# A change to a kernel

A Trainium2 kernel in raw Bass. Each change is traced through the code before it is run; then its result is given, and at the end why.

## The inputs

The reference program's inputs, by name, type and shape:

~~~text
x: float32 [8, 256, 128]
ctx_1024: float32 [8, 512, 128]
mask_1x1xSxS2_ff0: float32 [1, 1, 256, 512]
L0_xattn_Wq: float32 [128, 128]
L0_xattn_Wk: float32 [128, 128]
L0_xattn_Wv: float32 [128, 128]
L0_xattn_Wo: float32 [128, 128]
L0_ffn_gate_w: float32 [16, 128]
L0_ffn_bias_e: float32 [16]
L0_ffn_up_w: float32 [16, 64, 128]
L0_ffn_down_w: float32 [16, 128, 64]
L0_ffn_shared_up: float32 [256, 128]
L0_ffn_shared_down: float32 [128, 256]
L1_xattn_W: float32 [128, 256]
L1_xattn_b: float32 [128]
L1_ffn_w_router: float32 [128, 8]
L1_ffn_w_up: float32 [7, 128, 512]
L1_ffn_w_gate: float32 [7, 128, 512]
L1_ffn_w_down: float32 [7, 512, 128]
L1_ffn_ws_up: float32 [128, 512]
L1_ffn_ws_gate: float32 [128, 512]
L1_ffn_ws_down: float32 [512, 128]
L2_xattn_Wq: float32 [128, 128]
L2_xattn_bq: float32 [128]
L2_xattn_Aq: float32 [16, 128]
L2_xattn_Bq: float32 [128, 16]
L2_xattn_Wf: float32 [256, 128]
L2_xattn_bf: float32 [256]
L2_xattn_Af: float32 [16, 128]
L2_xattn_Bf: float32 [256, 16]
L2_xattn_Wp: float32 [128, 128]
L2_xattn_bp: float32 [128]
L2_xattn_Ap: float32 [16, 128]
L2_xattn_Bp: float32 [128, 16]
L2_ffn_gate: float32 [128, 8]
L2_ffn_experts_w1: float32 [8, 128, 512]
L2_ffn_experts_w2: float32 [8, 512, 128]
L2_ffn_experts_w3: float32 [8, 128, 512]
L3_xattn_Wq: float32 [128, 128]
L3_xattn_bq: float32 [128]
L3_xattn_Wk: float32 [128, 128]
L3_xattn_bk: float32 [128]
L3_xattn_Wv: float32 [128, 128]
L3_xattn_bv: float32 [128]
L3_xattn_Wo: float32 [128, 128]
L3_xattn_bo: float32 [128]
L3_ffn_expert_sel: float32 [64, 128]
L3_ffn_keys: float32 [64, 128, 128]
L3_ffn_values: float32 [64, 128, 128]
~~~

## The kernel

This version passes the check below. Parts that the changes do not touch are left out, as marked.

~~~python
from contextlib import ExitStack
import numpy as np
import concourse.bass as bass
from concourse import mybir
F32 = mybir.dt.float32
BF16 = mybir.dt.bfloat16
F16 = mybir.dt.float16
I32 = mybir.dt.int32
U32 = mybir.dt.uint32
ACT = mybir.ActivationFunctionType
ALU = mybir.AluOpType
AX = mybir.AxisListType
ds = bass.ds
P = 128
B = 8
TOK = 256
N = B * TOK
NT = N // P
TPB = TOK // P
CTX = 512
# ... lines 21 to 45 left out
    def __init__(self, eng, sem, base=0):
        self.eng, self.sem, self.base, self.n = eng, sem, base, 0
# ... lines 48 to 55 left out
class Core:
    def __init__(self, nc, ctx, out):
# ... lines 58 to 78 left out
        self.norm = {n: self.sem("norm_" + n) for n in ("stats", "var", "std", "by_dve", "by_act", "turned", "kept")}
# ... lines 80 to 95 left out
    def sem(self, name):
        return self.ctx.enter_context(self.nc.semaphore(name))
# ... lines 98 to 104 left out
    def sem(self, name):
        s = self.signals.enter_context(self.c.nc.semaphore(self.tag + name))
        self.sems.append(s)
        return s
# ... lines 109 to 122 left out
def need(eng, sem, n):
    if not isinstance(n, int) or n > 0:
        eng.wait_ge(sem, n)
def norm_phase(c, n):
    nc = c.nc
    stat, var, std, turned, kept = c.norm["stats"], c.norm["var"], c.norm["std"], c.norm["turned"], c.norm["kept"]
# ... lines 129 to 132 left out
    with nc.Block() as block:
# ... lines 134 to 151 left out
        def _(act):
# ... lines 153 to 158 left out
            for q in range(QUADS):
                act.wait_ge(turned, QUADS * n + q + 1)
                nc.scalar.copy(c.xnT[:, 512 * q:512 * q + 512], c.bank[q][:, :]).then_inc(kept, 1)
        @block.tensor
        def _(pe):
            for t in range(NT):
# ... lines 165 to 167 left out
                if t % 4 == 3:
                    last.then_inc(turned, 1)
# ... lines 170 to 183 left out
def attention_phase(c, layer, arg):
# ... lines 185 to 192 left out
    with Phase(c, tag) as ph:
        sb, sem = ph.sb, ph.sem
# ... lines 195 to 283 left out
        with nc.Block() as block:
# ... lines 285 to 591 left out
            def _(act):
# ... lines 593 to 616 left out
                def keep_v(b, bank=misc):
                    reach(act, proj_v, b + 1)
                    reach(act, pv_done, GROUPS * (b - 1))
                    nc.scalar.copy(V[:, b % 2, :, :, 0:D], bank[:, 0:keys].rearrange("k (t h d) -> k t h d", t=kt_n, h=H)).then_inc(full_v, 1)
                def keep_max(b, g):
                    reach(act, turned_m, 2 * b + g + 1)
                    reach(act, aug[(b - 1) % 2][g], 32 * ((b - 1) // 2 + 1))
                    nc.scalar.copy(m_rows[:, g, :], misc[:, :].bitcast(BF16)[0:2 * PARTS * 4, TOK * g:TOK * g + TOK]).then_inc(rows_m, 1)
                def keep_sums(b, g):
# ... lines 626 to 628 left out
                    nc.scalar.copy(oT[:, G % 2, :], o_bank[G % 2][:, 0:TOK]).then_inc(kept_s, 1)
# ... lines 630 to 633 left out
                def keep_o(b):
                    reach(act, turned_o, b + 1)
                    nc.scalar.copy(attnT[:, :], misc[:, 0:TOK]).then_inc(kept_o, 1)
                def keep_xT(q):
                    act.wait_ge(turned_n, q + 1)
                    nc.scalar.copy(c.xnT[:, 512 * q:512 * q + 512], x_bank[q][:, :]).then_inc(kept_n, 1)
# ... lines 640 to 664 left out
                if causal:
                    act.wait_ge(bias_row_out, 1)
                    nc.scalar.copy(bias_all[:, :], misc[:, 0:P]).then_inc(bias_kept, 1)
# ... lines 668 to 1042 left out
class Router0:
    def __init__(self, c, ph, arg):
# ... lines 1045 to 1067 left out
        self.turned, self.kept, self.copied = ph.sem("r_turned"), ph.sem("r_kept"), ph.sem("r_copied")
# ... lines 1069 to 1084 left out
    def pe_weights(self, pe):
        nc, c = self.c.nc, self.c
        pe.wait_ge(self.ready, 1)
        for t in range(NT):
            out = c.bank[6 + t // 8][:, :].bitcast(BF16)[0:PARTS * E0, P * (t % 8):P * (t % 8) + P]
            last = nc.tensor.transpose(out, self.part[:, t, :, :].rearrange("p m e -> p (m e)"), c.ident_bf[:, :])
            if t % 8 == 7:
                last.then_inc(self.turned, 1)
        pe.wait_ge(self.kept, 2)
# ... lines 1094 to 1100 left out
    def act_weights(self, act):
        nc, c = self.c.nc, self.c
        for half in range(2):
            act.wait_ge(self.turned, half + 1)
            nc.scalar.copy(self.partT[:, 1024 * half:1024 * half + 1024],
                           c.bank[6 + half][:, :].bitcast(BF16)[0:PARTS * E0, :]).then_inc(self.kept, 1)
# ... lines 1107 to 1133 left out
        before = c.const[:, BEFORE_AT:BEFORE_AT + 16].rearrange("p (g h) -> p g h", g=4).unsqueeze(1).to_broadcast([P, NT, 4, 4])
# ... lines 1135 to 1170 left out
def layer1_attention(c, arg):
    nc = c.nc
    with Phase(c, "a1_") as ph:
# ... lines 1174 to 1178 left out
        with nc.Block() as block:
# ... lines 1180 to 1197 left out
            def _(act):
                nc.scalar.mul(mean[:, :], c.ctx_sum[:, :], 1.0 / CTX).then_inc(mean_ready, 1)
                act.wait_ge(rows_out, 1)
                nc.scalar.copy(rows[:, :], c.bank[7][0:B, 0:P]).then_inc(rows_ready, 1)
# ... lines 1202 to 1223 left out
class Routes3:
    def __init__(self, c, ph, arg):
        self.c, self.arg, self.E, self.K, self.last = c, arg, E3, 4, E3 - 1
        sb, sem = ph.sb, ph.sem
# ... lines 1228 to 1239 left out
        self.before = sb("before", [P, NT + 1, E], BF16)
# ... lines 1241 to 1263 left out
        self.turned, self.kept, self.logits, self.exped = sem("r_turned"), sem("r_kept"), sem("r_logits"), sem("r_exped")
# ... lines 1265 to 1304 left out
    def pe_turn(self, pe, b):
# ... lines 1306 to 1309 left out
        last.then_inc(self.turned, 1)
    def act_keep(self, act, b):
        act.wait_ge(self.turned, b + 1)
        need(act, self.logits, b - 1)
        self.c.nc.scalar.copy(self.xT[:, b % 2, :], self.turn_bank[:, 0:TOK]).then_inc(self.kept, 1)
    def pe_logits(self, pe, b):
        nc = self.c.nc
        pe.wait_ge(self.loaded, 16)
        pe.wait_ge(self.kept, b + 1)
# ... lines 1319 to 1378 left out
        for t in range(TPB * b, TPB * b + TPB):
            for j in range(K):
                pool.indirect_dma_start(out=c.rows3[:, :], out_offset=bass.IndirectOffsetOnAxis(ap=self.pos[:, K * t + j:K * t + j + 1], axis=0),
                                        in_=c.xn[:, t, :], in_offset=None).then_inc(c.scattered, 16)
    def pe_count(self, pe):
        pe.wait_ge(self.picked, NT // TPB)
        self.c.nc.tensor.matmul(self.count_bank[:, 0:self.E], self.ones_bf[:, :], self.before[:, NT, :], start=True, stop=True).then_inc(self.counted, 1)
    def dve_table(self, dve):
        nc, c, v, chain, E, cum = self.c.nc, self.c, self.c.nc.vector, self.chain, self.E, self.cum
        dve.wait_ge(self.counted, 1)
        chain.link(v.tensor_scalar(self.tiles_i[:, :], self.count_bank[:, 0:E], float(P - 1), None, ALU.add))
        chain.link(v.tensor_scalar(self.tiles_i[:, :], self.tiles_i[:, :], 7, None, ALU.logical_shift_right))
        chain.add(v.tensor_copy(self.tiles_f[:, :], self.tiles_i[:, :]))
        chain.link(v.tensor_copy(cum[:, 0, :], self.tiles_i[:, :]))
        now, d = 0, 1
        while d < E:
            chain.add(v.tensor_copy(cum[:, 1 - now, 0:d], cum[:, now, 0:d]))
            chain.link(v.tensor_tensor(cum[:, 1 - now, d:], cum[:, now, d:], cum[:, now, 0:E - d], ALU.add))
            now, d = 1 - now, 2 * d
        self.ends = cum[:, now, :]
        part, table = c.const[:, PART_AT:PART_AT + 1], self.table_f
        chain.link(v.tensor_scalar(cum[:, 1 - now, :], cum[:, now, :], part, None, ALU.is_le))
        chain.add(v.tensor_reduce(table[:, 0:1], cum[:, 1 - now, :], AX.X, ALU.add))
        chain.link(v.tensor_tensor(cum[:, 2, :], cum[:, 1 - now, :], self.tiles_f[:, :], ALU.mult))
        chain.add(v.tensor_scalar(table[:, 1:2], table[:, 0:1], float(self.last), None, ALU.min))
        chain.link(v.tensor_reduce(table[:, 2:3], cum[:, 2, :], AX.X, ALU.add))
        chain.link(v.tensor_tensor(table[:, 2:3], part, table[:, 2:3], ALU.subtract))
        v.scalar_tensor_tensor(out=table[:, 3:4], in0=table[:, 0:1], scalar=float(REGION // P), in1=table[:, 2:3],
                               op0=ALU.mult, op1=ALU.add).then_inc(self.table_done, 1)
        chain.link(v.reciprocal(self.gate[:, :, :], self.top[:, :, 0:self.K]))
        chain.add(v.tensor_scalar(self.gate[:, :, :], self.gate[:, :, :], -1.0, None, ALU.mult))
        dve.wait_ge(self.table_in, 32)
        quarters = P // 4
        fields = c.const[0:1, FIELD_AT:FIELD_AT + 4].unsqueeze(1).to_broadcast([1, quarters, 4])
        pairs = self.first_row_f[:, :].rearrange("o (s j) -> o s j", j=2)
        chain.add(v.scalar_tensor_tensor(out=self.first_mix[:, :], in0=pairs[:, :, 1], scalar=float(TILE_FIELD), in1=pairs[:, :, 0],
                                         op0=ALU.mult, op1=ALU.add))
        chain.link(v.tensor_tensor(self.owner_mix[:, :].rearrange("o (s j) -> o s j", j=4), self.owner_row[:, :].rearrange("o (s j) -> o s j", j=4),
                                   fields, ALU.mult))
        chain.link(v.tensor_reduce(self.owner_row[:, 0:quarters], self.owner_mix[:, :].rearrange("o (s j) -> o s j", j=4), AX.X, ALU.add))
        v.tensor_copy(self.owner[:, 0:quarters], self.owner_row[:, 0:quarters])
        v.tensor_copy(self.first_pair[:, :], self.first_mix[:, :])
        chain.link(v.tensor_tensor(self.delta[:, :], self.ends, self.tiles_f[:, :], ALU.subtract))
        chain.link(v.scalar_tensor_tensor(out=self.delta[:, :], in0=self.delta[:, :], scalar=float(P), in1=self.region[:, :],
                                          op0=ALU.mult, op1=ALU.subtract))
    def dve_packed(self, dve, g):
        v, chain, K, E = self.c.nc.vector, Count(dve, self.packing), self.K, self.E
        chain.n = 4 * g
        n = NT * K // 4
        at = slice(n * g, n * g + n)
        spread = self.spread_all[:, at, :]
        chain.link(v.tensor_tensor(spread, self.hot[:, :, :, :].rearrange("p t k e -> p (t k) e")[:, at, :],
                                   self.delta[:, :].unsqueeze(1).to_broadcast([P, n, E]), ALU.mult))
        chain.link(v.tensor_reduce(self.shift_f[:, at], spread, AX.X, ALU.add))
        chain.link(v.tensor_tensor(self.shift_f[:, at], self.shift_f[:, at], self.pos_f[:, at], ALU.add))
        chain.add(v.tensor_copy(self.pos_out[:, at], self.shift_f[:, at]))
def layer3_attention(c, arg, routes):
    nc = c.nc
    KT = CTX // P
    with Phase(c, "a3_") as ph:
        sb, sem = ph.sb, ph.sem
        w = sb("w", [P, 4, P], F32)
        bias_qk = sb("bias_qk", [P, 2], F32)
        bias_q = sb("bias_q", [P, 1], F32)
        bias_vo = sb("bias_vo", [P, 2, P], F32)
        ctxT = sb("ctxT", [P, 2, CTX], F32)
        qT = sb("qT", [P, 2, TOK], F32)
        kT = sb("kT", [P, 2, CTX], F32)
        v = sb("v", [P, 2, KT, P], F32)
        neg_max = sb("neg_max", [P, 2, TPB], F32)
        total = sb("total", [P, 2, TPB], F32)
        inverse = sb("inverse", [P, 2, TPB], F32)
        prob = sb("prob", [P, 2, TPB, CTX], F32)
        probT = sb("probT", [P, KT, TOK], F32)
        headT = sb("headT", [P, TOK], F32)
        back = sb("back", [P, 8, P], F32)
        back_used, pre_step, pre_var, pre_std = sem("back_used"), sem("pre_step"), sem("pre_var"), sem("pre_std")
        pre_scaled, pre_turned, pre_kept = sem("pre_scaled"), sem("pre_turned"), sem("pre_kept")
        loaded, biased = sem("loaded"), sem("biased")
        ctx_in = [sem(f"ctx_in{p}") for p in range(2)]
# ... lines 1459 to 1465 stand in the diff
        scale = float(P) ** -0.5
        with nc.Block() as block:
            @block.sync
            def _(sp):
                sp.dma_start(w[:, :, :], arg["a3_w"]).then_inc(loaded, 16)
                sp.dma_start(bias_qk[:, :], arg["a3_bias_qk"]).then_inc(loaded, 16)
                sp.dma_start(bias_vo[:, :, :], arg["a3_bias_vo"]).then_inc(loaded, 16)
                zero_used(c, sp)
                for b in range(B):
                    need(sp, proj_k, b - 1)
                    need(sp, proj_v, b - 1)
                    sp.dma_start(ctxT[:, b % 2, :], arg["ctxT"][:, b, :]).then_inc(ctx_in[b % 2], 16)
                    if b == 1:
                        routes.load(sp)
                routes.rows_from_columns(sp)
            @block.tensor
            def _(pe):
                def project(b):
                    p = b % 2
                    pe.wait_ge(ctx_in[p], 16 * (b // 2) + 16)
                    need(pe, full_k, b)
                    need(pe, routes.exped, b - 2)
                    nc.tensor.matmul(k_bank[:, :], w[:, 1, :], ctxT[:, p, :], start=True, stop=True).then_inc(proj_k, 1)
                    need(pe, full_v, b)
                    need(pe, routes.placed, b - 3)
                    for t in range(KT):
                        last = nc.tensor.matmul(v_bank[:, P * t:P * t + P], ctxT[:, p, P * t:P * t + P], w[:, 2, :], start=True, stop=True)
                    last.then_inc(proj_v, 1)
                def project_q(b):
                    pe.wait_ge(pre_kept, b + 1)
                    nc.tensor.matmul(q_bank[:, 0:TOK], w[:, 0, :], c.xnT[:, TOK * b:TOK * b + TOK], start=True, stop=True).then_inc(proj_q, 1)
                def turn_x(b):
                    pe.wait_ge(pre_scaled, TPB * (b + 1))
                    need(pe, full_q, b)
                    need(pe, routes.kept, b - 2)
                    for t in range(TPB):
                        last = nc.tensor.transpose(q_bank[:, P * t:P * t + P], c.xn[:, TPB * b + t, :], c.ident[:, :])
                    last.then_inc(pre_turned, 1)
                def find_logits(b):
                    pe.wait_ge(full_q, b + 1)
                    pe.wait_ge(full_k, b + 1)
                    for t in range(TPB):
                        need(pe, exp_done, 2 * b + t - 1)
                        nc.tensor.matmul(l_bank[t][:, :], qT[:, b % 2, P * t:P * t + P], kT[:, b % 2, :], start=True, stop=True).then_inc(logits, 1)
# ... lines 1510 to 1521 stand in the diff
                        last = nc.tensor.matmul(o_bank[:, 0:TOK], v[:, b % 2, k, :], probT[:, k, :], start=(k == 0), stop=(k == KT - 1))
                    last.then_inc(head_out, 1)
                def project_out(b):
                    pe.wait_ge(head_kept, b + 1)
                    for t in range(TPB):
                        last = nc.tensor.matmul(o_bank[:, TOK + P * t:TOK + P * t + P], headT[:, P * t:P * t + P], w[:, 3, :],
                                                start=True, stop=True)
                    last.then_inc(out_done, 1)
                pe.wait_ge(loaded, 48)
                turn_x(0)
                project(0)
                project_q(0)
                find_logits(0)
                for b in range(B):
                    turn(b)
                    if b < B - 1:
                        project(b + 1)
                    weigh(b)
                    if b < B - 1:
                        turn_x(b + 1)
                    project_out(b)
                    if b < B - 1:
                        project_q(b + 1)
                        find_logits(b + 1)
                    if b >= 1:
                        pe.wait_ge(full_q, min(b + 2, B))
                        routes.pe_turn(pe, b - 1)
                    if b >= 2:
                        pe.wait_ge(full_v, min(b + 2, B))
                        routes.pe_rank(pe, b - 2)
                    if b >= 1:
                        pe.wait_ge(full_k, min(b + 2, B))
                        routes.pe_logits(pe, b - 1)
                routes.pe_turn(pe, B - 1)
                routes.pe_rank(pe, B - 2)
                routes.pe_logits(pe, B - 1)
                routes.pe_rank(pe, B - 1)
                routes.pe_count(pe)
            @block.scalar
            def _(act):
                def project(b):
                    act.wait_ge(proj_k, b + 1)
                    need(act, logits, 2 * b - 2)
                    nc.scalar.activation(kT[:, b % 2, :], k_bank[:, :], ACT.Identity, bias=bias_qk[:, 1:2]).then_inc(full_k, 1)
                def project_q(b):
                    act.wait_ge(proj_q, b + 1)
                    nc.scalar.activation(qT[:, b % 2, :], q_bank[:, 0:TOK], ACT.Identity, bias=bias_q[:, :], scale=scale).then_inc(full_q, 1)
                def pre_root(b):
                    at = routes.tiles(b)
                    act.wait_ge(pre_var, b + 1)
                    nc.scalar.activation(c.std[:, at], c.rstd[:, at], ACT.Sqrt).then_inc(pre_std, 1)
                def pre_keep(b):
                    act.wait_ge(pre_turned, b + 1)
                    nc.scalar.copy(c.xnT[:, TOK * b:TOK * b + TOK], q_bank[:, 0:TOK]).then_inc(pre_kept, 1)
                def exps(b):
                    for t in range(TPB):
                        act.wait_ge(max_done, 2 * b + t + 1)
                        need(act, turned, 2 * b - 3 + t)
                        need(act, inv_done, b - 1)
                        nc.scalar.activation(prob[:, b % 2, t, :], l_bank[t][:, :], ACT.Exp, bias=neg_max[:, b % 2, t:t + 1],
                                             accum_out=total[:, b % 2, t:t + 1]).then_inc(exp_done, 1)
                act.wait_ge(loaded, 48)
                nc.scalar.mul(bias_q[:, :], bias_qk[:, 0:1], scale).then_inc(biased, 1)
                act.wait_ge(biased, 1)
                pre_root(0)
                pre_keep(0)
                project(0)
                project_q(0)
# ... lines 1590 to 1595 stand in the diff
                        project(b + 1)
                    act.wait_ge(head_out, b + 1)
                    need(act, out_done, b)
                    nc.scalar.copy(headT[:, :], o_bank[:, 0:TOK]).then_inc(head_kept, 1)
                    if b < B - 1:
                        pre_keep(b + 1)
                        project_q(b + 1)
                    if b >= 1:
                        routes.act_keep(act, b - 1)
                    if b < B - 1:
                        exps(b + 1)
                    if b >= 1:
                        routes.act_exp(act, b - 1)
                    if b + 2 < B:
                        pre_root(b + 2)
                routes.act_std(act, B - 1)
                routes.act_keep(act, B - 1)
                routes.act_exp(act, B - 1)
            @block.vector
            def _(dve):
                def keep_v(b):
                    dve.wait_ge(proj_v, b + 1)
                    need(dve, head_out, b - 1)
                    nc.vector.tensor_tensor(v[:, b % 2, :, :], v_bank[:, :].rearrange("p (t d) -> p t d", t=KT),
                                            bias_vo[:, 0:1, :].to_broadcast([P, KT, P]), ALU.add).then_inc(full_v, 1)
                def maxima(b):
                    for t in range(TPB):
                        dve.wait_ge(logits, 2 * b + t + 1)
                        nc.vector.tensor_reduce(neg_max[:, b % 2, t:t + 1], l_bank[t][:, :], AX.X, ALU.max, negate=True).then_inc(max_done, 1)
                pre = Count(dve, pre_step)
                def combine(b):
                    for n in range(2 * TPB * b, 2 * TPB * (b + 1)):
                        dve.wait_ge(c.back_in[n % 8], 16 * ((NT + n) // 8 + 1))
                        xs = c.x[:, TPB + n // 2, :]
                        if n % 2:
                            dve.wait_ge(back_used, n)
                        nc.vector.scalar_tensor_tensor(out=xs, in0=back[:, n % 8, :], scalar=c.gate2[:, n // 2, n % 2:n % 2 + 1], in1=xs,
                                                       op0=ALU.mult, op1=ALU.add).then_inc(back_used, 1)
                    dve.wait_ge(back_used, 2 * TPB * (b + 1))
                    for t in range(TPB * b, TPB * b + TPB):
                        pre.add(c.take_stats(TPB + t))
                    pre.wait()
                    for t in range(TPB * b, TPB * b + TPB):
                        pre.add(nc.vector.bn_aggr(c.mean_var[:, t, :], c.stats[:, TPB + t, :]))
                    pre.wait()
                    at = routes.tiles(b)
                    nc.vector.tensor_scalar(c.rstd[:, at], c.mean_var[:, at, 1], EPS, None, ALU.add).then_inc(pre_var, 1)
                def pre_scale(b):
                    at = routes.tiles(b)
                    dve.wait_ge(pre_std, b + 1)
                    pre.link(nc.vector.reciprocal(c.rstd[:, at], c.std[:, at]))
                    for t in range(TPB * b, TPB * b + TPB):
                        nc.vector.tensor_scalar(c.xn[:, t, :], c.x[:, TPB + t, :], c.mean_var[:, t, 0:1],
                                                c.rstd[:, t:t + 1], ALU.subtract, ALU.mult).then_inc(pre_scaled, 1)
                def pre_bias(b):
                    dve.wait_ge(pre_scaled, TPB * (b + 1))
                    xs = c.x[:, TPB * b + TPB:TPB * b + 2 * TPB, :]
                    nc.vector.tensor_tensor(xs, xs, bias_vo[:, 1:2, :].to_broadcast([P, TPB, P]), ALU.add).then_inc(bias_added, 1)
                def add_to_x(b):
                    dve.wait_ge(out_done, b + 1)
                    dve.wait_ge(inv_done, b + 1)
                    dve.wait_ge(bias_added, b + 1)
                    for t in range(TPB):
                        xs = c.x[:, TPB * b + TPB + t, :]
                        last = nc.vector.scalar_tensor_tensor(out=xs, in0=o_bank[:, TOK + P * t:TOK + P * t + P], scalar=inverse[:, b % 2, t:t + 1],
                                                              in1=xs, op0=ALU.mult, op1=ALU.add)
                    last.then_inc(x_done, 1)
                    dve.wait_ge(x_done, b + 1)
                dve.wait_ge(loaded, 48)
                routes.dve_constants(dve)
                combine(0)
                pre_scale(0)
                keep_v(0)
                combine(1)
# ... lines 1670 to 1679 stand in the diff
                    pre_bias(b)
                    if b < B - 1:
                        keep_v(b + 1)
                    if b >= 2:
                        routes.dve_pick(dve, b - 2)
                    if b < B - 1:
                        maxima(b + 1)
                    if b >= 2:
                        routes.dve_place(dve, b - 2)
                    if b + 2 < B:
                        combine(b + 2)
                    add_to_x(b)
                    routes.dve_variance(dve, b)
                    if b + 2 < B:
                        pre_scale(b + 2)
                routes.dve_scale(dve, B - 1)
                routes.dve_pick(dve, B - 2)
                routes.dve_place(dve, B - 2)
                routes.dve_pick(dve, B - 1)
                routes.dve_place(dve, B - 1)
                routes.dve_table(dve)
                for g in range(4):
                    routes.dve_packed(dve, g)
            @block.gpsimd
            def _(pool):
                def gather(b):
                    for n in range(2 * TPB * b, 2 * TPB * (b + 1)):
                        need(pool, back_used, n - 7)
                        pool.indirect_dma_start(out=back[:, n % 8, :], out_offset=None, in_=c.rows_out2[:, :],
                                                in_offset=bass.IndirectOffsetOnAxis(ap=c.pos2[:, n:n + 1], axis=0)).then_inc(c.back_in[n % 8], 16)
                gather(0)
                gather(1)
                for b in range(B + 2):
                    if b + 2 < B:
                        gather(b + 2)
                    if b >= 2:
                        routes.pool_scatter(pool, b - 2)
        release_used(c)
def layer3(c, arg):
    with Phase(c, "r3_") as ph:
        routes = Routes3(c, ph, arg)
        layer3_attention(c, arg, routes)
        experts_phase(c, 3, arg, routes)
class Experts:
    def __init__(self, layer):
        self.layer = layer
        self.gated = layer != 3
        self.E = E3 if layer == 3 else E_GATED
        self.K = {1: 1, 2: 2, 3: 4}[layer]
        self.last = self.E - 2 if layer == 1 else self.E - 1
        self.before = {1: 0, 2: NT, 3: 3 * NT}[layer]
        self.cols = GATED_COLS if self.gated else 2 * P
        self.tiles = N * self.K // P + self.E
        self.per_step = 1 if self.gated else 4
        self.steps = self.tiles // self.per_step
        assert self.steps % 4 == 0 and self.tiles * P <= TABLE and self.tiles <= P
def in_slots(T, slot):
    for k in range(T + 2):
        slot(0, k)
def experts_phase(c, layer, arg, routes=None):
    nc = c.nc
    m = Experts(layer)
    E, K, T, W = m.E, m.K, m.steps, m.per_step * P
    PER_SLOT = 16 if routes is None else 32
    weights, weights_in = (c.wb, c.w2_in) if layer == 2 else (c.wa, c.w1_in if layer == 1 else c.w3_in)
    with Phase(c, f"e{layer}_") as ph:
        sb, sem = ph.sb, ph.sem
        if routes is None:
            w_router = sb("w_router", [P, E], F32) if layer != 1 else c.e1_router
            key = sb("key", [P, NT, E], F32)
            top = sb("top", [P, NT, 8], F32)
            at = sb("at", [P, NT, 8], U32)
            at_f = sb("at_f", [P, NT, K], F32)
            gate = sb("gate", [P, NT, K], F32) if layer == 1 else c.gate2
            small = sb("small", [P, 2, NT], F32)
            at_bf = sb("at_bf", [P, NT, K], BF16)
            iota_bf = sb("iota_bf", [P, E], BF16)
            hot = sb("hot", [P, NT, K, E], BF16)
            chosen = sb("chosen", [P, NT, E], BF16)
            sums = sb("sums", [P, 2, NT + 1, E], BF16)
# ... lines 1760 to 1975 left out
        def copy_up(eng, copy, k, first, done):
            need(eng, up_done, k - 1)
            at = entry(eng, k)
            for j in (first, first + 1):
                last = copy(up_w[:, k % 2, P * j:P * j + P], weights[:, ds(field(at, j), P)])
# ... lines 1981 to 1985 left out
        with nc.Block() as block:
# ... lines 1987 to 2094 left out
            def _(act):
                def slot(s, k):
                    if not m.gated and alive(s, k, 1):
                        copy_up(act, nc.scalar.copy, k + 1, 0, up_w_act)
# ... lines 2099 to 2108 left out
                if not m.gated:
                    act.wait_ge(weights_in, 16 * 8)
                    copy_up(act, nc.scalar.copy, 0, 0, up_w_act)
# ... lines 2112 to 2213 left out
~~~

## The check

Each version is built for the chip and then run in the instruction-level simulator with its race detector on. The run must end, and the outputs must be finite and agree with the reference within bounds. A version can fail by a data race, a semaphore race, a deadlock, NaN or inf, wrong values, a read of memory that it has not written, or a refusal by the build. The simulator fills memory that was never written with NaN and refuses most reads of bytes that still belong to an earlier tile.

## Change 1, to the kernel above

~~~diff
--- before.py
+++ after.py
@@ -1459,7 +1459,7 @@
         proj_q, proj_k, proj_v = sem("proj_q"), sem("proj_k"), sem("proj_v")
         full_q, full_k, full_v = sem("full_q"), sem("full_k"), sem("full_v")
         logits, max_done, exp_done = sem("logits"), sem("max_done"), sem("exp_done")
-        turned, kept = sem("turned"), sem("kept")
+        turned, kept, kept_act = sem("turned"), sem("kept"), sem("kept_act")
         head_out, head_kept, out_done = sem("head_out"), sem("head_kept"), sem("out_done")
         inv_done, x_done, bias_added = sem("inv_done"), sem("x_done"), sem("bias_added")
         k_bank, q_bank, v_bank, l_bank, p_bank, o_bank = c.bank[0], c.bank[1], c.bank[2], c.bank[3:5], c.bank[5:7], c.bank[7]
@@ -1510,12 +1510,13 @@
                 def turn(b):
                     for t in range(TPB):
                         pe.wait_ge(exp_done, 2 * b + t + 1)
-                        need(pe, kept, 2 * b + t - 1)
+                        need(pe, (kept, kept_act)[t], b)
                         for k in range(KT):
                             last = nc.tensor.transpose(p_bank[t][:, P * k:P * k + P], prob[:, b % 2, t, P * k:P * k + P], c.ident[:, :])
                         last.then_inc(turned, 1)
                 def weigh(b):
-                    pe.wait_ge(kept, 2 * b + 2)
+                    pe.wait_ge(kept, b + 1)
+                    pe.wait_ge(kept_act, b + 1)
                     pe.wait_ge(full_v, b + 1)
                     need(pe, x_done, b)
                     for k in range(KT):
@@ -1590,6 +1591,9 @@
                 pre_root(1)
                 exps(0)
                 for b in range(B):
+                    act.wait_ge(turned, 2 * b + 2)
+                    need(act, head_out, b)
+                    nc.scalar.copy(probT[:, :, P:2 * P], p_bank[1][:, :].rearrange("p (k q) -> p k q", k=KT)).then_inc(kept_act, 1)
                     if b >= 1:
                         routes.act_std(act, b - 1)
                     if b < B - 1:
@@ -1670,10 +1674,10 @@
                 maxima(0)
                 pre_scale(1)
                 for b in range(B):
-                    for t in range(TPB):
-                        dve.wait_ge(turned, 2 * b + t + 1)
-                        need(dve, head_out, b)
-                        nc.vector.tensor_copy(probT[:, :, P * t:P * t + P], p_bank[t][:, :].rearrange("p (k q) -> p k q", k=KT)).then_inc(kept, 1)
+                    dve.wait_ge(turned, 2 * b + 1)
+                    need(dve, head_out, b)
+                    nc.vector.tensor_copy(probT[:, :, 0:P], p_bank[0][:, :].rearrange("p (k q) -> p k q", k=KT)).then_inc(kept, 1)
+                    dve.wait_ge(turned, 2 * b + 2)
                     nc.vector.reciprocal(inverse[:, b % 2, :], total[:, b % 2, :]).then_inc(inv_done, 1)
                     if b >= 1:
                         routes.dve_scale(dve, b - 1)
~~~

### Trace

1. Hunks, in the diff's order.
- Semaphores: `kept_act` is created through `ph.sem`, beside `turned` and `kept`.
- PE `turn(b)`: the wait before overwriting `p_bank[t]` (banks 5 and 6) becomes `need(pe, (kept, kept_act)[t], b)`.
- PE `weigh(b)`: `kept >= 2b+2` becomes `kept >= b+1` and `kept_act >= b+1`.
- ACT: the head of trip b gains waits on `turned` and `head_out`, and a copy of `p_bank[1]` into `probT[:, :, P:2*P]`, incrementing `kept_act`.
- DVE: the loop over t becomes one copy of `p_bank[0]` into `probT[:, :, 0:P]`, then a wait for `turned >= 2b+2` before the reciprocal.

2. Do the new counts match the old meaning? TOK is 256, so TPB is 2 and the tuple index covers t = 0 and 1. The old `2b+t-1` asked for the copy of (b-1, t). At b=1 it was 1 for t=0 and 2 for t=1; at b=4, 7 and 8. Now `kept` rises once per trip and stands at b after the copy of trip b-1; `kept_act` likewise. At b=1 each bank needs 1, at b=4 it needs 4, at b=7 it needs 7. At b=0 `need` emits nothing, and no copy from these banks exists yet. Each wait names the engine that reads that bank.

3. Can `weigh` read a half of `probT` that is not written? It reads `probT[:, k, :]`, all 256 columns. Columns 0 to 127 come from DVE with `.then_inc(kept, 1)`, columns 128 to 255 from ACT with `.then_inc(kept_act, 1)`. For b=0 both counts must be 1, for b=3 both 4, for b=7 both 8. The increments sit on the copies themselves, so they fire on completion. Every byte read is covered.

4. Can the ACT copy overwrite `probT` while `weigh(b-1)` still reads it? `need(act, head_out, b)` stands in front. `head_out` is incremented by the last matmul of the k loop; matmuls complete in program order, as the Trainium skill's tensor engine page states. At b=1 the wait is for 1, at b=7 for 7. DVE carries the same wait. That also orders each new write after the previous write of that half, since `weigh` waited for it. The two halves share no bytes, so ACT and DVE writing together do not overlap.

5. PSUM banks: `p_bank` is `c.bank[5:7]`. ACT reads bank 6 after `turned >= 2b+2`, which the second transpose group of trip b raises; DVE reads bank 5 after `2b+1`. While DVE reads bank 5, PE may write bank 6, and ACT and DVE may read at the same time; the Trainium skill's PSUM page makes collisions a matter of the same bank and quadrant, and these are different banks. Bank 6 is next written in `turn(b+1)` with t=1, behind `kept_act >= b+1`. What of the Routes3 helpers, whose bank choices are partly left out? Printed calls put `pe_turn`, `pe_rank` and `pe_logits` behind `full_q`, `full_v` and `full_k`, and `pe_count` comes last, after `weigh(7)` waited for `kept_act >= 8`. PE thus issues none of its tail work with the last bank 6 read still open.

6. Is the new operand legal? ScalarE may read PSUM and write SBUF. The source `(k q) -> k q` with KT = 512/128 = 4 gives [128, 4, 128] in fp32, one 2 KiB bank. The destination is [128, 4, 128] with row step 256, inside `probT` [P, 4, 256]. Both sides start on partition 0 and are fp32, so nothing is rounded. Shapes agree.

7. Does the removed DVE copy take a wait with it? It held `turned >= 2b+2`, which ordered the reciprocal of `total[:, b % 2, :]` after both exps of trip b. The line `dve.wait_ge(turned, 2 * b + 2)` stays before the reciprocal, and PE raised that count only after `exp_done >= 2b+2`. At b=0, `turned` 2 follows `exp_done` 2. `total` is reused by `exps(b+1)` only after `need(act, inv_done, b)`, unchanged. `prob` reuse still waits on `turned`. `inverse` reuse is behind DVE's own `x_done` wait in `add_to_x`. All of these stand.

8. Neighbours on ACT: before the copy stand `exps(0)` or the previous trip's `act_exp` and `pre_root`; after it, `act_std(b-1)` and `project(b+1)`. By the printed names none reads `probT`. The consumer is PE, which waits. No same-engine read-after-write arises.

9. Deadlock: ACT now blocks on `turned >= 2b+2` before `act_std(b-1)`. First trip: `turned` = 2 needs `exp_done` 1 and 2, both from `exps(0)` ahead of the loop. PE then does `project(1)`, whose `full_k` 1 comes from ACT's earlier `project(0)` and `full_v` 1 from `keep_v(0)` on DVE before its loop. `weigh(0)` gets `kept` 1 and `kept_act` 1.

10. Middle trip, b=3: does PE need `act_std(2)` before `turn(3)`? PE's trip 2 ends with `pe_turn(1)`, `pe_rank(0)` and `pe_logits(1)`. Batch 1's std is `act_std(1)`, issued by ACT in trip 2, ahead of the new wait; `act_keep(1)` also lies there, and `exps(3)` too. `turn(3)` needs `kept` 3 and `kept_act` 3 from trip 2 copies. `act_std(2)` serves `dve_scale(2)` in DVE trip 3, after DVE's own waits for `turned` 7 and 8, and `pe_turn(2)` comes in PE's trip 3. So nothing needed by `turn(3)` sits behind the new ACT wait. PE's `project(4)` asks `routes.exped` 2 and `placed` 1, the counts for helper calls in trip 2 or earlier; the bodies of those helpers are left out, but their positions are unchanged.

11. Last trip, b=7: `turned` must reach 16, from `turn(7)` after `exps(7)` in ACT's trip 6. ACT then takes `act_std(6)`, skips `project`, and waits `head_out` 8, which `weigh(7)` gives after `kept` 8 and `kept_act` 8. No cycle.

12. Semaphore race: `kept` has DVE as sole incrementer and `kept_act` has ACT, one per trip, ordered by `head_out` between trips. `turned` is still raised by PE only. `kept_act` goes through the same `ph.sem` list as its neighbours. The semaphore total cannot be formed from the printed lines; the growth is one.

13. Weighing: no fault was found. The riskiest new access is ACT's read of bank 6 against the next transpose there, closed by `need(pe, (kept, kept_act)[t], b)`; the second is the full-width read in `weigh`, closed by its two waits. The remaining doubt lies in the unprinted Routes3 bodies and the semaphore total. The forecast is that the version passes.

Verdict before the run: it passes the check (chance of passing: 94 in 100).

### Result

The version passed the check. It also gave the right result on a Trainium2 chip.

## Why change 1 passed

A near version failed with a data race:

~~~text
RaceCondition: Single-core race (core 0)
READ(a3_total) without proper synchronization with prior op WRITE(a3_total) which is Activation instruction #776, but this READ is only synchronized with Activation instructions through #775.
Prior Instruction I-20239 : ACT Activation wait:S[a3_max_done]>=2 out=[dt.float32@a3_prob_set+512:[[2048, 128], [1, 512]], dt.float32@a3_total_set+1:[[4, 128], [1, 1]]] in=[dt.float32@bank4_set:[[512, 128], [1, 512]], dt.float32@a3_neg_max_set+1:[[4, 128], [1, 1]], 1, 0] func=ActivationFunctionType.Exp  update:S[a3_exp_done]++1
[cut]
~~~

From that version to this one:

~~~diff
--- before.py
+++ after.py
@@ -1678,4 +1678,5 @@
                     need(dve, head_out, b)
                     nc.vector.tensor_copy(probT[:, :, 0:P], p_bank[0][:, :].rearrange("p (k q) -> p k q", k=KT)).then_inc(kept, 1)
+                    dve.wait_ge(turned, 2 * b + 2)
                     nc.vector.reciprocal(inverse[:, b % 2, :], total[:, b % 2, :]).then_inc(inv_done, 1)
                     if b >= 1:
~~~

The reciprocal is the weak place. It reads both columns of `total[:, b % 2, :]`, which the ACT exps write through `accum_out`. Before the change, DVE met `turned >= 2b+2` as the wait of its own t=1 `probT` copy, and the reciprocal followed. The change gives that copy to ACT, so DVE's remaining copy needs only `turned >= 2b+1`. The added `dve.wait_ge(turned, 2 * b + 2)` restores the order: PE raises that count only after `pe.wait_ge(exp_done, 2 * b + t + 1)` with t=1, which is `exp_done >= 2b+2`.

The near version differs by that line alone. Its message names a write of `a3_total_set+1` by an Exp that reads `bank4_set` and waits for `a3_max_done` >= 2: batch 0, t=1. The reader was synchronized only through Activation #775, while the write is #776. With `turned >= 1`, only the t=0 exp is known to be complete. The message as shown does not print the reading instruction; it is the reciprocal, the only read of `total`, a buffer local to `layer3_attention`, whose lines all stand in the listing or the diff. The rule comes from the code's semaphore chain and the message: a read of what another engine writes in the same Block, with no barrier between, must come behind a wait for a count that implies every such write of its operand.

Bank 6 is held against the next transposes by `kept_act` in `turn`, and the read of ACT's half of `probT` by `kept_act` in `weigh`.

The trace in hindsight. Step 7 decided it: it asked which wait left with the removed DVE copy, found `turned >= 2b+2`, and followed it through `exp_done >= 2b+2` to both exps. The near version's message confirms that this wait carries the `total` dependence. Step 13 ranked the bank 6 read and the full-width `probT` read as riskiest and left this one out, though step 7 had closed it. Step 10 rested partly on left-out helper bodies, and step 12 on a semaphore total that cannot be formed; the passing run, which ended after a successful build, settles both for this version.

To carry over. When a copy moves to another engine, list what later instructions on the old engine got from that copy's wait, including operands the copy never touched, and check that a wait of equal strength still stands before each of them.
